# A change to a kernel

A Trainium2 kernel in raw Bass. Each change is traced through the code before it is run; then its result is given, and at the end why.

## The inputs

From the reference program:

~~~python
kernel_name = 'mk_xattn_ffn_d2_seqx_r8_52d185'
~~~

The reference program's inputs, by name, type and shape:

~~~text
x: float32 [4, 256, 256]
ctx_512: float32 [4, 256, 64]
mask_SxS2_bk1: bool [256, 256]
mask_BxS2_bf0: bool [4, 256]
L0_xattn_Wq: float32 [2048, 256]
L0_xattn_w_kc_q: float32 [16, 128, 192]
L0_xattn_w_kc_kv: float32 [16, 128, 64]
L0_xattn_W_qr: float32 [16, 192, 64]
L0_xattn_W_kr: float32 [16, 64, 64]
L0_xattn_Wo: float32 [256, 2048]
L0_ffn_w_fc: float32 [1024, 256]
L0_ffn_w_proj: float32 [256, 1024]
L1_xattn_Wq: float32 [64, 64]
L1_xattn_bq: float32 [64]
L1_xattn_Wk: float32 [64, 64]
L1_xattn_bk: float32 [64]
L1_ffn_w_router: float32 [256]
L1_ffn_b_router: float32 []
L1_ffn_norm1_w: float32 [256]
L1_ffn_wv: float32 [256, 256]
L1_ffn_bv: float32 [256]
L1_ffn_wo: float32 [256, 256]
L1_ffn_norm2_w: float32 [256]
L1_ffn_w_gate: float32 [256, 704]
L1_ffn_w_up: float32 [256, 704]
L1_ffn_w_down: float32 [704, 256]
~~~

## The kernel

This version passes the check below. Parts that the changes do not touch are left out, as marked.

~~~python
from contextlib import ExitStack
import concourse.bass as bass
from concourse import mybir
ALU = mybir.AluOpType
ACT = mybir.ActivationFunctionType
AX = mybir.AxisListType.X
F32 = mybir.dt.float32
F32R = mybir.dt.float32r
BF16 = mybir.dt.bfloat16
U16 = mybir.dt.uint16
U8 = mybir.dt.uint8
ABSMAX = bass.bass_isa.ReduceOp.absmax
P = 128
B, S, D = 4, 256, 256
TOK = B * S
NT = TOK // P
DK = D // P
H, K, DC, DCQ, R = 16, 128, 64, 192, 64
PAIRS = H // 2
RT = 2 * DCQ // P
CH = 512
FF0 = 4 * D
FT0 = FF0 // P
FF1 = 704
FT1 = -(-FF1 // P)
HK1 = 64
FP8_MAX = 448.0
# ... lines 28 to 41 stand in the diff
W8_PIECES = 2 * DK * FF0 // PIECE
C_WQ = 0
C_KCQ = C_WQ + 2 * D
C_KCKV = C_KCQ + 2 * DCQ
C_WO = C_KCKV + 2 * DC
# ... lines 47 to 50 left out
A_ID = 0
A_CT = A_ID + P
A_ST = A_CT + S
# ... lines 54 to 61 left out
def build(nc, x, ctx_t, ctx_n, blob, const_a, const_b, wq1_t, wk1_t, attn_mask, key_mask,
          w_fc_t, w_proj_t, small, w_router, wv_t, wo, w_gate, w_up, w_down, out):
    with ExitStack() as ctx:
        def sb(name, shape, dt=F32):
            return ctx.enter_context(nc.sbuf_tensor(name, shape, dt))
        def sem(name):
            return ctx.enter_context(nc.semaphore(name))
        xs = sb("xs", [P, NT, D])
        xn = sb("xn", [P, NT, D])
# ... lines 71 to 77 stand in the diff
        wkvo = sb("wkvo", [P, PAIRS, D])
        prob = [sb(f"prob_{i}", [P, 2, S]) for i in range(PROBS)]
        probT = [sb(f"probT_{i}", [P, 2, S]) for i in range(2)]
        negmax = sb("negmax", [P, 2, 2])
        rsum = sb("rsum", [P, PROBS, 2])
        rinv = sb("rinv", [P, PROBS, 2])
        ctxn = prob[PROBS - 1][:].rearrange("p a s -> p (a s)").rearrange("p (t d) -> p t d", t=NT)
        cT = sb("cT", [P, PAIRS, TOK])
# ... lines 86 to 90 left out
        stats = sb("stats", [P, NT, 6])
# ... lines 92 to 104 left out
        pad = ca[:, A_CT:A_CT + P]
        ones = ca[:, A_ST:A_ST + P]
        wcol = sb("wcol", [P, 1])
        wdiag = sb("wdiag", [P, 2])
        ws = sb("ws", [P, 2])
        wsi = sb("wsi", [P, 2])
        wsi20 = sb("wsi20", [P, 2])
        spread = sb("spread", [P, 3, NT])
# ... lines 113 to 117 left out
        with ExitStack() as loop_only:
            def part(name, shape, dt=F32R):
                return loop_only.enter_context(nc.sbuf_tensor(name, shape, dt))
# ... lines 121 to 146 left out
        wst = xn[:].rearrange("p t d -> p (t d)")
        wst2 = ctxT[:].rearrange("p a t -> p (a t)")
# ... lines 149 to 160 left out
        bank = [ctx.enter_context(nc.psum_tensor(f"bank{i}", [P, 512], F32)) for i in range(8)]
        pq, pu, pT, pW = bank[0], bank[2], bank[4], bank[7]
        pS, pV = [bank[1], bank[3]], [bank[5], bank[6]]
# ... lines 164 to 169 left out
        d_wqk1, d_fc, d_pr, d_ffn1, d_wvo, d_out = (sem(n) for n in
# ... lines 171 to 178 left out
        kv_turned, kv_ready, kv_parts, kva_ready = (sem(n) for n in
                                                    ("kv_turned", "kv_ready", "kv_parts", "kva_ready"))
        prep_ready, w1_high, w1_parts = sem("prep_ready"), sem("w1_high"), sem("w1_parts")
        wqk_high, wqk_parts = sem("wqk_high"), sem("wqk_parts")
        wkvo_ready = sem("wkvo_ready")
        turned_high, kv_high = sem("turned_high"), sem("kv_high")
        rot_ready, joined, rope_high = sem("rot_ready"), sem("joined"), sem("rope_high")
        rope_low = sem("rope_low")
        u_high, ctx1_here, q_ready = sem("u_high"), sem("ctx1_here"), sem("q_ready")
        u_ready, u_copied = sem("u_ready"), sem("u_copied")
        scores_ready, max_ready, probs_ready = sem("scores_ready"), sem("max_ready"), sem("probs_ready")
        probsT_ready, probsT_copied = sem("probsT_ready"), sem("probsT_copied")
        sum_turned, normed, pv_ready, cT_copied = sem("sum_turned"), sem("normed"), sem("pv_ready"), sem("cT_copied")
        attn_ready, x1_ready = sem("attn_ready"), sem("x1_ready")
        wmax_ready, wmax_turned, wdiag_ready = sem("wmax_ready"), sem("wmax_turned"), sem("wdiag_ready")
        wmax_here, wscale_ready, wcast_ready, w8_ready = (sem(n) for n in
# ... lines 195 to 214 left out
        ident = ca[:, A_ID:A_ID + P]
# ... lines 216 to 223 left out
        def w8_piece(j):
            half, lo = j // (W8_PIECES // 2), j % (W8_PIECES // 2) * PIECE
            dst = (wfc8, wpr8)[half][:].rearrange("p a b -> p (a b)")
            return half, (wst, wst2)[half][:, lo:lo + PIECE], dst[:, lo:lo + PIECE], \
                bf_m[:].rearrange("p a t -> p (a t)")[:, j % 4 * PIECE:(j % 4 + 1) * PIECE]
# ... lines 229 to 249 left out
        def _(sp):
# ... lines 251 to 261 left out
            sp.dma_start(wst.rearrange("p (k f) -> p k f", k=DK),
                         w_fc_t.rearrange("(k p) f -> p k f", p=P)).then_inc(d_fc, 16)
            sp.wait_ge(kv_ready, 1)
            sp.dma_start(wst2.rearrange("p (k f) -> p k f", k=FT0),
                         w_proj_t.rearrange("(k p) f -> p k f", p=P)).then_inc(d_pr, 16)
# ... lines 267 to 269 left out
            sp.wait_ge(prep_ready, PREPS * PAIRS)
            sp.dma_start(wg, w_gate.rearrange("(k p) f -> p k f", p=P)).then_inc(d_ffn1, 16)
            sp.dma_start(wu, w_up.rearrange("(k p) f -> p k f", p=P)).then_inc(d_ffn1, 16)
            sp.wait_ge(scores_ready, NUNIT * PAIRS)
# ... lines 274 to 292 left out
        def _(pool):
            steps = [0]
            def in_order(ins):
                steps[0] += 1
                ins.then_inc(pool_step, 1)
                pool.wait_ge(pool_step, steps[0])
            def power(n, a, b, o):
                pool.wait_ge(variance_ready, n)
# ... lines 301 to 307 stand in the diff
            def turn_keys(i, tab):
                t = ca[:, tab:tab + S].unsqueeze(1).to_broadcast([P, B, S])
                cv = ctxT[:, i, :].rearrange("p (b s) -> p b s", b=B)
                pool.tensor_tensor(cv, cv, t, ALU.mult).then_inc(kv_turned, 1)
            def join(n, z):
                pool.wait_ge(rot_ready, RT * n + 2 + z)
                low, up, rz = rots(n)
                if z:
                    pool.tensor_tensor(rz[:, 0, :], rz[:, 0, :], rz[:, 1, :], ALU.add).then_inc(joined, 1)
                else:
                    pool.tensor_tensor(low, low, up, ALU.add).then_inc(joined, 1)
            def norm_probs(n):
                pool.wait_ge(sum_turned, n + 1)
                p = prob[n % PROBS]
                pool.tensor_tensor(p[:], p[:], rinv[:, n % PROBS, :].unsqueeze(2).to_broadcast([P, 2, S]),
                                   ALU.mult).then_inc(normed, 1)
            turn_keys(0, A_CT)
            join(0, 0)
            join(0, 1)
            turn_keys(1, A_ST)
# ... lines 328 to 334 stand in the diff
            hd = DC // 2
            for a in range(2):
                pool.tensor_tensor(ka[:, :, a, :], cx[:, :, a, :], cosn[:, a, :].unsqueeze(1).to_broadcast([P, B, DC]),
                                   ALU.mult)
                for lo, other in ((0, hd), (hd, 0)):
                    ins = pool.tensor_tensor(kt[:, :, a, lo:lo + hd], cx[:, :, a, other:other + hd],
                                             sinn[:, a, lo:lo + hd].unsqueeze(1).to_broadcast([P, B, hd]), ALU.mult)
            in_order(ins)
            in_order(pool.tensor_tensor(kv_rows, kv_rows, kt.rearrange("p b a d -> p (b a) d"), ALU.add))
# ... lines 344 to 356 stand in the diff
            for b in range(B):
                mb = mbias[:, 2 * b:2 * b + 2, :]
                kb = ktmp[:, b * S:(b + 1) * S].unsqueeze(1).to_broadcast([P, 2, S])
                in_order(pool.tensor_scalar(mb, mA[:], MASKED, None, ALU.mult))
                ins = pool.tensor_tensor(mb, mb, kb, ALU.add)
            ins.then_inc(mbias_ready, 1)
            pool.wait_ge(d_small, 16)
            pool.wait_ge(rot_ready, ALLQ)
# ... lines 365 to 376 left out
            for t in range(NT):
                pool.tensor_scalar(xn[:, t, :], xs[:, t, :], negmean[:, t:t + 1], xscale[:, t:t + 1],
                                   ALU.add, ALU.mult).then_inc(v_ready, 1)
# ... lines 380 to 386 left out
            pool.tensor_tensor(qk1[:], xs[:], xn[:], ALU.add).then_inc(base_ready, 1)
        @block.scalar
        def _(act):
            def turned_copy(first, dst, done, parts):
                for n, i in enumerate(parts):
                    act.wait_ge(turned, first + n + 1)
                    act.copy(dst[:, i % 2, (i // 2) * CH:(i // 2 + 1) * CH], bank[4 + i][:]).then_inc(done, 1)
            def fold_copy(f, i):
                pW = fold_bank(f, i)
                act.wait_ge(prep_ready, PREPS * f + i + 1)
                if i < 2:
                    for to, src in w1_parts_of(w1[f % 2][0], i, pW):
                        ins = act.copy(to, src)
                    ins.then_inc(w1_high, 1)
                elif i == 2:
                    act.copy(wqk[f % 2][0][:], pW[:, 0:RT * P]).then_inc(wqk_high, 1)
                else:
                    act.copy(wkvo[:, f, :], pW[:, 0:D]).then_inc(wkvo_ready, 1)
# ... lines 405 to 409 left out
            def rope_high_xy(n):
                act.wait_ge(joined, 2 * n + 1)
                if n >= 2:
                    act.wait_ge(u_ready, RT * (n - 2) + 2)
                act.copy(qr[n % 2][0][:, 0:2, :], rots(n)[0]).then_inc(rope_high, 1)
            def rope_high_z(n):
                act.wait_ge(joined, 2 * n + 2)
                if n >= 2:
                    act.wait_ge(u_ready, RT * (n - 2) + 3)
                act.copy(qr[n % 2][0][:, 2, :], rots(n)[2][:, 0, :]).then_inc(rope_high, 1)
            def u_copy(n):
                act.wait_ge(u_ready, RT * (n + 1))
                if n >= 2:
                    act.wait_ge(scores_ready, NUNIT // 2 * (n - 1))
                for h in range(2):
                    lo, hi = h * DC, (h + 1) * DC
                    ins = act.copy(uT[n % 2][lo:hi, h, :], pu[lo:hi, :])
                ins.then_inc(u_high, 1)
            fold_copy(0, 3)
            fold_copy(1, 0)
            rope_high_xy(0)
            rope_high_z(0)
            fold_copy(1, 1)
            act.wait_ge(kv_ready, 1)
            act.copy(kvT[0][:], ktmp[:]).then_inc(kv_high, 1)
            rope_high_xy(1)
# ... lines 436 to 479 stand in the diff
                    act.activation(steps_x[:, t, :], xn[:, t, :], ACT.Abs, scale=2.0 ** 20).then_inc(m_ready, 1)
            def x8T_copies(c):
                act.wait_ge(x8T_ready, c + 1)
                for k in range(DK):
                    act.copy(x8T[:, k, c * CH:(c + 1) * CH],
                             bank[4 + 2 * c + k][:].bitcast(BF16)[:, 0:CH]).then_inc(x8T_copied, 1)
# ... lines 486 to 491 left out
            for i in range(2):
                for c in range(2):
                    n = 2 * i + c
                    act.wait_ge(qk_ready, n + 1)
                    act.activation(proj1[:, i, c * CH:(c + 1) * CH], bank[4 + n][0:HK1, :], ACT.Identity,
                                   bias=sm[0:HK1, M_BQ + i:M_BQ + i + 1]).then_inc(qk_copied, 1)
# ... lines 498 to 501 left out
            for n in range(2 * FT0):
                z_square(n)
                if n in QK_AFTER:
                    b = QK_AFTER.index(n)
                    act.wait_ge(qk_ready, 4 + b + 1)
                    act.activation(qk1[:, 2 * b:2 * b + 2, :].rearrange("p a s -> p (a s)"), bank[4 + b][:], ACT.Copy,
                                   scale=float(HK1) ** -0.5).then_inc(qk_copied, 1)
            act.wait_ge(hscale_ready, 1)
            act.wait_ge(w8_ready, W8_PIECES)
            act.wait_ge(mbias_ready, 1)
            act.wait_ge(z2_ready, 2 * FT0)
            for t in range(NT):
# ... lines 514 to 519 left out
                act.activation(v, r, ACT.Copy, scale=sc[:, 0:1]).then_inc(square_ready, 1)
            for k in range(DK):
                act.wait_ge(vo_ready, k + 1)
                act.activation(wvo[:, k, :], bank[k][:, 0:D], ACT.Copy,
                               scale=sm[:, M_N1 + k:M_N1 + k + 1]).then_inc(vo_copied, 1)
            act.wait_ge(vo_ready, 3)
            act.copy(bvo, bank[2][:, 0:D]).then_inc(vo_copied, 1)
            def softmax(c):
                act.wait_ge(gated_ready, c + 1)
                for t in range(4 * c, 4 * c + 4):
                    act.activation(xn[:, t, :], xn[:, t, :], ACT.Exp, bias=c_m[:, t:t + 1],
                                   accum_out=ssq[:, t:t + 1]).then_inc(soft_ready, 1)
# ... lines 532 to 553 left out
        def _(dve):
            steps = [0]
            def in_order(ins):
                steps[0] += 1
                ins.then_inc(dve_step, 1)
                dve.wait_ge(dve_step, steps[0])
# ... lines 560 to 578 left out
            def w1_low(f, i):
                dve.wait_ge(w1_high, 2 * f + i + 1)
                for (to, src), (high, _) in zip(w1_parts_of(w1[f % 2][1], i, fold_bank(f, i)),
                                                w1_parts_of(w1[f % 2][0], i, fold_bank(f, i))):
                    ins = dve.tensor_tensor(to, src, high.bitcast(F32), ALU.subtract)
                ins.then_inc(w1_parts, 1)
            def wqk_low(f):
                dve.wait_ge(wqk_high, f + 1)
                dve.tensor_tensor(wqk[f % 2][1][:], fold_bank(f, 2)[:, 0:RT * P], wqk[f % 2][0][:].bitcast(F32),
                                  ALU.subtract).then_inc(wqk_parts, 1)
            def turned_low(i):
                dst = (i % 2, slice((i // 2) * CH, (i // 2 + 1) * CH))
# ... lines 591 to 597 left out
            def rope(m):
                n, r = m // RT, m % RT
                low, up, rz = rots(n)
                dve.wait_ge(q_ready, m + 1)
                src = q_bank(m)
                if r == 0:
                    if n >= 2:
                        dve.wait_ge(rope_low, 2 * n - 1)
                    dve.tensor_tensor(tokens(low[:, 0, :]), tokens(src[:]), angles(cosq, 0), ALU.mult)
                    ins = dve.tensor_tensor(tokens(low[:, 1, :]), tokens(src[:]), angles(sinq, 0), ALU.mult)
                elif r == 1:
                    dve.tensor_tensor(tokens(up[:, 0, :]), tokens(src[:]), angles(sinq, 1), ALU.mult)
                    ins = dve.tensor_tensor(tokens(up[:, 1, :]), tokens(src[:]), angles(cosq, 1), ALU.mult)
                else:
                    if n >= 2:
                        dve.wait_ge(rope_low, 2 * n)
                    dve.tensor_tensor(tokens(rz[:, 0, :]), tokens(src[:]), angles(cosq, 2), ALU.mult)
                    for lo, to in ((0, DC), (DC, 0)):
                        ins = dve.tensor_tensor(tokens(rz[to:to + DC, 1, :]), tokens(src[lo:lo + DC, :]),
                                                angles(sinq, 2, lo, lo + DC), ALU.mult)
                ins.then_inc(rot_ready, 1)
            def rope_lows(n, half):
                dve.wait_ge(rope_high, 2 * n + half + 1)
                r = slice(0, 2) if half == 0 else slice(2, 3)
                src = rots(n)[0] if half == 0 else rots(n)[2][:, 0:1, :]
                dve.tensor_tensor(qr[n % 2][1][:, r, :], src, qr[n % 2][0][:, r, :].bitcast(F32),
                                  ALU.subtract).then_inc(rope_low, 1)
# ... lines 625 to 633 left out
            dve.tensor_copy(ident16[:], ident).then_inc(ident16_ready, 1)
# ... lines 635 to 642 left out
            def u_low(n):
                dve.wait_ge(u_high, n + 1)
                for h in range(2):
                    lo, hi, other = h * DC, (h + 1) * DC, (1 - h) * DC
                    ins = dve.tensor_tensor(uT[n % 2][other:other + DC, h, :], pu[lo:hi, :],
                                            uT[n % 2][lo:hi, h, :].bitcast(F32), ALU.subtract)
                ins.then_inc(u_copied, 1)
# ... lines 650 to 655 left out
            rope(4)
            rope_lows(0, 1)
            dve.wait_ge(kv_turned, 2)
            dve.tensor_tensor(ktmp[:], ctxT[:, 0, :], ctxT[:, 1, :], ALU.add).then_inc(kv_ready, 1)
            w1_low(1, 1)
            dve.wait_ge(kv_high, 1)
            dve.tensor_tensor(kvT[1][:], ktmp[:], kvT[0][:].bitcast(F32), ALU.subtract).then_inc(kv_parts, 1)
            u_low(0)
# ... lines 664 to 734 stand in the diff
            dve.tensor_scalar(negmean[:], mean, -1.0, None, ALU.mult)
            dve.tensor_tensor(spread[:, 0, :], spread[:, 0, :], mean, ALU.subtract)
            in_order(dve.tensor_tensor(spread[:, 1, :], mean, spread[:, 1, :], ALU.subtract))
            in_order(dve.tensor_tensor(spread[:, 2, :], spread[:, 0, :], spread[:, 1, :], ALU.max))
            newton(2, rstd)
            in_order(dve.tensor_tensor(spread[:, 0, :], spread[:, 2, :], rstd[:], ALU.mult))
            dve.tensor_reduce(pad[:, 0:1], spread[:, 0, :], AX, ALU.max).then_inc(pad_ready, 1)
# ... lines 742 to 744 left out
            dve.tensor_scalar(cast[:, 0:1], sc[:, 4:5], FP8_MAX * 1e-6, row0, ALU.max, ALU.mult).then_inc(cast_ready, 1)
# ... lines 746 to 748 left out
            dve.wait_ge(w8_ready, W8_PIECES)
            dve.tensor_scalar(xscale[:], rstd[:], sc[:, 3:4], None, ALU.mult).then_inc(inv_ready, 1)
            for t in range(NT):
# ... lines 752 to 754 left out
                dve.scalar_tensor_tensor(out=x8[:, t, :], in0=steps_x[:, t, :], scalar=1.5 * 2.0 ** 14, in1=xn[:, t, :],
                                         op0=ALU.max, op1=ALU.subtract).then_inc(x8_ready, 1)
            for n in range(2 * FT0):
                c, ft = n // FT0, n % FT0
                dve.wait_ge(z_ready, n + 1)
                dve.tensor_scalar(relu[:, ft, c * CH:(c + 1) * CH], bank[n % 4][:], 0.0, 0.0, ALU.max, ALU.max,
                                  accum_out=zmax[:, n:n + 1]).then_inc(z_copied, 1)
            dve.wait_ge(z_copied, 2 * FT0)
            dve.wait_ge(everywhere, 1)
            dve.tensor_reduce(pad[:, 0:1], zmax[:], AX, ALU.max).then_inc(pad_ready, 1)
# ... lines 765 to 775 left out
            dve.tensor_scalar(cast[:, 2:3], sc[:, 6:7], ws[:, 1:2], row0, ALU.mult, ALU.mult).then_inc(cast_ready, 1)
            dve.wait_ge(everywhere, 2)
            dve.tensor_copy(sc[:, 0:3], bank[3][:, 0:3]).then_inc(hscale_ready, 1)
# ... lines 779 to 785 left out
            half = NT // 2
# ... lines 787 to 875 left out
            for n in range(2 * FT1):
# ... lines 877 to 886 left out
                if n == 4:
                    dve.wait_ge(d_router, 16)
                    for t in range(NT):
                        ins = dve.scalar_tensor_tensor(out=wst2[:, t * D:(t + 1) * D], in0=xn[:, t, :], scalar=1.0,
                                                       in1=wr[:], op0=ALU.mult, op1=ALU.mult,
                                                       accum_out=score[:, t:t + 1])
# ... lines 893 to 895 left out
                if 0 <= t:
                    dve.wait_ge(base_ready, 1)
                    dve.tensor_tensor(atbuf(t), atbuf(t), qk1[:, t, :], ALU.add).then_inc(base_added, 1)
# ... lines 899 to 905 left out
        def _(pe):
# ... lines 907 to 916 left out
                pe.matmul(o, a[0], b[1], start=False, stop=False)
                return pe.matmul(o, a[1], b[0], start=False, stop=stop)
            def prep(f, i):
                if i == 0:
                    pe.wait_ge(d_blob[f % NBLOB], 16 * (f // NBLOB + 1))
# ... lines 922 to 933 stand in the diff
                    o = pW[:, 0:2 * DCQ].rearrange("p (u h n) -> p u h n", u=2, h=2)
                    for h in range(2):
                        ins = pe.matmul(o[:, :, h, :], w_view(f, C_WQ, D)[:, h, i * P:(i + 1) * P],
                                        w_view(f, C_KCQ, DCQ)[:, h, :].rearrange("p (u n) -> p u n", u=2),
                                        start=True, stop=True)
                elif i == 2:
# ... lines 940 to 948 left out
            def latent_q(m):
                f, c, r = m // QSTEPS, m % QSTEPS // RT, m % RT
                if m % QSTEPS == 0:
                    pe.wait_ge(w1_parts, 2 * f + 2)
                if m in (0, RT):
                    pe.wait_ge(turned_copied, 2 * c + 2)
                if m > QSTEPS:
                    pe.wait_ge(rot_ready, m)
                elif m == QSTEPS:
                    pe.wait_ge(rot_ready, 1)
                for k in range(DK):
                    ins = product(q_bank(m)[:], [w[:, k, r * P:(r + 1) * P] for w in w1[f % 2]],
                                  [w[:, k, c * CH:(c + 1) * CH] for w in xnT], k == 0, k == DK - 1)
                ins.then_inc(q_ready, 1)
            def latent_u(n, r):
                f = n // 2
                pe.wait_ge(rope_low, 2 * n + r // 2 + 1)
                if r == 0:
                    pe.wait_ge(wqk_parts, f + 1)
                    if n:
# ... lines 969 to 977 stand in the diff
                else:
                    pe.wait_ge(rot_ready, 2 + n)
                for st in range(2):
                    at = (b % 2) * S + st * P
                    for i in range(2):
# ... lines 983 to 990 stand in the diff
                else:
                    pe.wait_ge(rot_ready, QSTEPS)
                for lt in range(2):
                    for st in range(2):
# ... lines 995 to 1013 stand in the diff
            turn(0, lambda t: xn[:, t, :], norm_ready, 0, (0, 1))
            prep(0, 2)
            turn(0, lambda t: xn[:, t, :], norm_ready, 0, (2, 3))
            for m in range(RT):
                latent_q(m)
            prep(0, 3)
            prep(1, 0)
            for m in range(RT, QSTEPS):
                latent_q(m)
            prep(1, 1)
            for r in range(RT):
# ... lines 1025 to 1083 stand in the diff
                pe.wait_ge(cast_ready, n)
                pe.matmul(bank[n + 1][:, 0:w], ones, cast[:, 0:w], start=True, stop=True).then_inc(everywhere, 1)
            def turn_x8(c):
                for t in range(4 * c, 4 * c + 4):
                    pe.wait_ge(x8_ready, t + 1)
                    for k in range(DK):
                        ins = pe.transpose(bank[4 + 2 * c + k][:].bitcast(BF16)[:, t % 4 * P:(t % 4 + 1) * P],
# ... lines 1091 to 1113 left out
            pe.wait_ge(w8_ready, W8_PIECES)
# ... lines 1115 to 1235 left out
    cut = P - HALF
# ... lines 1237 to 1264 left out
~~~

## The check

Each version is built for the chip and then run in the instruction-level simulator with its race detector on. The run must end, and the outputs must be finite and agree with the reference within bounds. A version can fail by a data race, a semaphore race, a deadlock, NaN or inf, wrong values, a read of memory that it has not written, or a refusal by the build. The simulator fills memory that was never written with NaN and refuses most reads of bytes that still belong to an earlier tile. The race detector takes semaphore waits and drains, with what follows from them, as order. Queue order serves between TensorE's matmuls and transposes, except in the row-tile case below; on another engine it does not order a compute instruction's write after an earlier compute instruction's read, whatever the distance. It also counts as data races, when nothing orders them, two engines on one PSUM bank and 32-partition quadrant, reads included; two matmuls from different row tiles of one tiling mode into one bank and quadrant; and two Pool instructions in which different Q7 cores both read or both write the same 16 partitions, the cores being counted from each operand's start partition. A wait on an engine's compute instruction covers its earlier compute instructions. Most reads of SBUF or PSUM bytes last written under another tensor's name are refused, padding included.

## Change 1, to the kernel above

~~~diff
--- before.py
+++ after.py
@@ -28,14 +28,30 @@
 MASKED = -1.5e38
 NUNIT = 2 * B
 SLOTS = 12
-OUT_BANK = (0, 7, 2, 1, 3, 4, 5, 6)
-EARLY = 3
+OUT_BANK = (0, 7, 2, 1)
+AHEAD = 4
 PREPS = 4
 PROBS = 3
 QK_AFTER = (4, 6, 11, 13)
 QSTEPS = 2 * RT
 ALLQ = PAIRS * QSTEPS
 GROUPS = 2 * PAIRS
+STEP = SLOTS // 2
+UNIT_AT = {0: 0, 1: 1, 3: 2, 4: 3}
+TURN_AFTER = 3
+CONTEXT_AT = 17
+LAST = STEP * (GROUPS - 1) + CONTEXT_AT + 3
+LAST_PAIR = SLOTS * PAIRS
+PREP_AT = (1, 5, 7, 11)
+def unit_at(s):
+    n, k = s // STEP - 2, UNIT_AT.get(s % STEP)
+    return 4 * n + k if k is not None and 0 <= n < GROUPS else None
+def batch_at(s):
+    n, late = divmod(s - CONTEXT_AT, STEP // 2)
+    return n if late == 0 and 0 <= n < B * PAIRS else None
+def last_pair_at(s):
+    n, late = divmod(s - LAST_PAIR - 7, STEP // 2)
+    return n if late == 0 and 0 <= n < B else None
 HALF = DCQ // 2
 Q_BANK = (0, 1, 3, 4, 5, 6)
 PIECE = 512
@@ -71,7 +87,7 @@
         ca = sb("ca", [P, CA])
         cb = sb("cb", [P, CB])
         ctxT = sb("ctxT", [P, 2, TOK])
-        kva = sb("kva", [P, (2 * NT + 1) * DC])
+        kva = sb("kva", [P, NT, DC])
         ktmp = sb("ktmp", [P, TOK])
         blobs = sb("blobs", [P, NBLOB * BLOB])
         wb = [blobs[:, i * BLOB:(i + 1) * BLOB] for i in range(NBLOB)]
@@ -301,7 +317,6 @@
                 pool.tensor_tensor(o, a, b, ALU.pow).then_inc(power_ready, 1)
             in_order(pool.memset(minus_half[:], -0.5))
             pool.memset(cast[:], 0.0)
-            in_order(pool.memset(kva[:], 0.0))
             power(1, c_ve[:], minus_half[:], c_y[:])
             pool.wait_ge(d_ca, 16)
             pool.wait_ge(d_ctx, 32)
@@ -328,7 +343,7 @@
             join(1, 0)
             kt = bf_m[:].rearrange("p a t -> p (a t)").bitcast(F32)[:, 0:NT * DC].rearrange("p (b a d) -> p b a d", b=B, a=2)
             cx = ctxn.rearrange("p (b a) d -> p b a d", b=B)
-            kv_rows = kva[:, DC:].rearrange("p (t d) -> p t d", t=NT)[:, :, 0:DC]
+            kv_rows = kva[:]
             ka = kv_rows.rearrange("p (b a) d -> p b a d", b=B)
             cosn = ca[:, A_CN:A_CN + 2 * DC].rearrange("p (a d) -> p a d", a=2)
             sinn = ca[:, A_SN:A_SN + 2 * DC].rearrange("p (a d) -> p a d", a=2)
@@ -344,13 +359,12 @@
             pool.memset(ones, 1.0)
             pool.memset(pad, 0.0).then_inc(kva_ready, 1)
             join(1, 1)
-            for it in range(1, PAIRS + 1):
-                for slot in range(SLOTS):
-                    m = QSTEPS * it + slot // 2
-                    if 2 <= slot <= NUNIT + 1:
-                        norm_probs(NUNIT * (it - 1) + slot - 2)
-                    if slot % 2 == 1 and m < ALLQ and m % RT:
-                        join(m // RT, m % RT - 1)
+            for s in range(SLOTS, LAST + 1):
+                m = s // 2
+                if unit_at(s - 1) is not None:
+                    norm_probs(unit_at(s - 1))
+                if s % 2 == 1 and m < ALLQ and m % RT:
+                    join(m // RT, m % RT - 1)
             pool.wait_ge(d_mask, 32)
             in_order(pool.tensor_scalar(ktmp[:].rearrange("p (b s) -> p b s", b=B), mK[:], MASKED, None,
                                         ALU.mult))
@@ -436,44 +450,44 @@
             u_copy(0)
             fold_copy(1, 2)
             fold_copy(1, 3)
-            for it in range(1, PAIRS + 1):
-                f, g = it, it - 1
-                for slot in range(SLOTS):
-                    m = QSTEPS * it + slot // 2
-                    if 4 <= slot <= NUNIT + 3:
-                        n = NUNIT * g + slot - 4
-                        act.wait_ge(probsT_ready, n + 1)
-                        if n >= 2:
-                            act.wait_ge(pv_ready, n - 1)
-                        act.copy(probT[n % 2][:].rearrange("p a s -> p (a s)"), pT[:]).then_inc(probsT_copied, 1)
-                    if 1 <= slot <= NUNIT:
-                        n = NUNIT * g + slot - 1
-                        act.wait_ge(max_ready, n + 1)
-                        if n >= PROBS:
-                            act.wait_ge(probsT_ready, n - PROBS + 1)
-                        elif n == PROBS - 1:
-                            act.wait_ge(kva_ready, 1)
-                        for st in range(2):
-                            ins = act.activation(prob[n % PROBS][:, st, :], pS[n % 2][:, st * S:(st + 1) * S], ACT.Exp,
-                                                 bias=negmax[:, n % 2, st:st + 1],
-                                                 accum_out=rsum[:, n % PROBS, st:st + 1])
-                        ins.then_inc(probs_ready, 1)
-                    if slot % 2 == 0 and m < ALLQ and m % RT == 2:
-                        rope_high_xy(m // RT)
-                    if slot % 2 == 0 and m < ALLQ + RT and m % RT == 0:
-                        rope_high_z(m // RT - 1)
-                    if slot % 2 == 1 and m % RT == 1 and m // RT - 1 < GROUPS:
-                        u_copy(m // RT - 1)
-                    if f + 1 < PAIRS and slot in (2, 4, 6, 8):
-                        fold_copy(f + 1, slot // 2 - 1)
-                    if 3 <= it < 3 + W8_PIECES // 2 and slot in (0, 11):
-                        j = 2 * (it - 3) + slot // 11
-                        half, src, _, step = w8_piece(j)
-                        act.wait_ge(wscale_ready, 1)
-                        if j >= 4:
-                            act.wait_ge(w8_ready, j - 3)
-                        act.activation(step, src, ACT.Abs, scale=wsi20[:, half:half + 1])
-                        act.activation(src, src, ACT.Copy, scale=wsi[:, half:half + 1]).then_inc(wcast_ready, 1)
+            for s in range(SLOTS, LAST + 1):
+                m, f, slot = s // 2, s // SLOTS, s % SLOTS
+                n = unit_at(s - TURN_AFTER - 1)
+                if n is not None:
+                    act.wait_ge(probsT_ready, n + 1)
+                    if n >= 2:
+                        act.wait_ge(pv_ready, n // 2)
+                    act.copy(probT[n % 2][:].rearrange("p a s -> p (a s)"), pT[:]).then_inc(probsT_copied, 1)
+                n = unit_at(s)
+                if n is not None:
+                    act.wait_ge(max_ready, n + 1)
+                    if n >= PROBS:
+                        act.wait_ge(probsT_ready, n - PROBS + 1)
+                    elif n == PROBS - 1:
+                        act.wait_ge(kva_ready, 1)
+                    for st in range(2):
+                        ins = act.activation(prob[n % PROBS][:, st, :], pS[n % 2][:, st * S:(st + 1) * S], ACT.Exp,
+                                             bias=negmax[:, n % 2, st:st + 1],
+                                             accum_out=rsum[:, n % PROBS, st:st + 1])
+                    ins.then_inc(probs_ready, 1)
+                if s % 2 == 0 and m < ALLQ and m % RT == 2:
+                    rope_high_xy(m // RT)
+                if s % 2 == 0 and m < ALLQ + RT and m % RT == 0:
+                    rope_high_z(m // RT - 1)
+                if s % 2 == 1 and m % RT == 1 and m // RT - 1 < GROUPS:
+                    u_copy(m // RT - 1)
+                if slot - 1 in PREP_AT and f + 1 < PAIRS:
+                    fold_copy(f + 1, PREP_AT.index(slot - 1))
+                if slot == 0 and 2 <= f < PAIRS:
+                    fold_copy(f, 3)
+                if 3 <= f < 3 + W8_PIECES // 2 and slot in (5, 11):
+                    j = 2 * (f - 3) + slot // 11
+                    half, src, _, step = w8_piece(j)
+                    act.wait_ge(wscale_ready, 1)
+                    if j >= 4:
+                        act.wait_ge(w8_ready, j - 3)
+                    act.activation(step, src, ACT.Abs, scale=wsi20[:, half:half + 1])
+                    act.activation(src, src, ACT.Copy, scale=wsi[:, half:half + 1]).then_inc(wcast_ready, 1)
             def step_sizes(c):
                 for t in range(4 * c, 4 * c + 4):
                     act.wait_ge(v_ready, t + 1)
@@ -664,71 +678,77 @@
             rope_lows(1, 0)
             rope(5)
             wqk_low(1)
-            for it in range(1, PAIRS + 1):
-                f, g = it, it - 1
-                for slot in range(SLOTS):
-                    m = QSTEPS * it + slot // 2
-                    if 1 <= slot <= NUNIT:
-                        n = NUNIT * g + slot - 1
-                        dve.wait_ge(scores_ready, n + 1)
-                        if n >= 2:
-                            dve.wait_ge(probs_ready, n - 1)
-                        dve.tensor_reduce(negmax[:, n % 2, :], pS[n % 2][:].rearrange("p (a s) -> p a s", a=2), AX, ALU.max,
-                                          negate=True).then_inc(max_ready, 1)
-                    if 2 <= slot <= NUNIT + 1:
-                        n = NUNIT * g + slot - 2
-                        dve.wait_ge(probs_ready, n + 1)
-                        dve.reciprocal(rinv[:, n % PROBS, :], rsum[:, n % PROBS, :]).then_inc(sum_turned, 1)
-                    if slot % 2 == 0 and m % RT == 2 and m // RT - 1 < GROUPS:
-                        u_low(m // RT - 1)
-                    if slot % 2 == 0 and m < ALLQ:
-                        rope(m)
-                    if slot % 2 == 1 and m < ALLQ and m % RT == 2:
-                        rope_lows(m // RT, 0)
-                    if slot % 2 == 1 and m < ALLQ + RT and m % RT == 0:
-                        rope_lows(m // RT - 1, 1)
-                    if slot >= 5 and slot % 2 == 1 and (slot - 5) // 2 < B:
-                        b = (slot - 5) // 2
-                        dve.wait_ge(pv_ready, NUNIT * g + 2 * b + 2)
-                        dve.tensor_copy(cT[:, g, b * S:(b + 1) * S], pV[b % 2][:, 0:S]).then_inc(cT_copied, 1)
-                    if f + 1 < PAIRS and slot in (2, 4):
-                        w1_low(f + 1, slot // 2 - 1)
-                    if f + 1 < PAIRS and slot == 6:
-                        wqk_low(f + 1)
-                    if it == 1 and slot == 10:
-                        dve.wait_ge(d_fc, 16)
-                        dve.wait_ge(kva_ready, 1)
-                        dve.tensor_reduce(pad[:, 0:1], wst, AX, ALU.max, apply_absolute_value=True)\
-                            .then_inc(wmax_ready, 1)
-                    if it == 1 and slot == 11:
-                        dve.wait_ge(d_pr, 16)
-                        dve.tensor_reduce(pad[:, 1:2], wst2, AX, ALU.max, apply_absolute_value=True)\
-                            .then_inc(wmax_ready, 1)
-                    if it == 2 and slot == 10:
-                        dve.wait_ge(wmax_turned, 1)
-                        in_order(dve.tensor_reduce(wcol[:], pW[:, 0:P], AX, ALU.max))
-                        dve.tensor_scalar(wdiag[:], ident[:, 0:2], wcol[:], None, ALU.mult).then_inc(wdiag_ready, 1)
-                    if it == 3 and slot == 0:
-                        dve.wait_ge(wmax_here, 1)
-                        in_order(dve.tensor_scalar(ws[:], pW[:, P:P + 2], 1.0 / FP8_MAX, 1e-6, ALU.mult, ALU.max))
-                        in_order(dve.reciprocal(wsi[:], ws[:]))
-                        dve.tensor_scalar(wsi20[:], wsi[:], 2.0 ** 20, None, ALU.mult).then_inc(wscale_ready, 1)
-                    if 3 <= it < 4 + W8_PIECES // 2 and slot in (1, 3):
-                        j = 2 * (it - 3) - (slot == 1)
-                        if 0 <= j < W8_PIECES:
-                            _, src, dst, step = w8_piece(j)
-                            dve.wait_ge(wcast_ready, j + 1)
-                            in_order(dve.scalar_tensor_tensor(out=src, in0=step, scalar=1.5 * 2.0 ** 14, in1=src,
-                                                              op0=ALU.max, op1=ALU.subtract))
-                            dve.scalar_tensor_tensor(out=dst, in0=step, scalar=1.5 * 2.0 ** 14, in1=src,
-                                                     op0=ALU.max, op1=ALU.subtract).then_inc(w8_ready, 1)
-            for t in range(NT):
-                dve.wait_ge(attn_ready, t + 1)
-                dve.tensor_tensor(xs[:, t, :], bank[OUT_BANK[t]][:, 0:D], xs[:, t, :], ALU.add).then_inc(x1_ready, 1)
-                dve.wait_ge(x1_ready, t + 1)
-                dve.bn_stats(stats[:, t, :], xs[:, t, :])
-                dve.tensor_reduce(spread[:, 0, t:t + 1], xs[:, t, :], AX, ALU.max)
-                ins = dve.tensor_reduce(spread[:, 1, t:t + 1], xs[:, t, :], AX, ALU.min)
+            def x1_tiles(i):
+                t = 2 * i
+                dve.wait_ge(attn_ready, i + 1)
+                dve.tensor_tensor(xs[:, t:t + 2, :].rearrange("p t d -> p (t d)"), bank[OUT_BANK[i]][:],
+                                  xs[:, t:t + 2, :].rearrange("p t d -> p (t d)"), ALU.add).then_inc(x1_ready, 1)
+                dve.wait_ge(x1_ready, i + 1)
+                for a in range(2):
+                    dve.bn_stats(stats[:, t + a, :], xs[:, t + a, :])
+                dve.tensor_reduce(spread[:, 0, t:t + 2], xs[:, t:t + 2, :], AX, ALU.max)
+                return dve.tensor_reduce(spread[:, 1, t:t + 2], xs[:, t:t + 2, :], AX, ALU.min)
+            for s in range(SLOTS, LAST + 1):
+                m, f, slot = s // 2, s // SLOTS, s % SLOTS
+                n = unit_at(s)
+                if n is not None:
+                    dve.wait_ge(scores_ready, n + 1)
+                    if n >= 2:
+                        dve.wait_ge(probs_ready, n - 1)
+                    dve.tensor_reduce(negmax[:, n % 2, :], pS[n % 2][:].rearrange("p (a s) -> p a s", a=2), AX, ALU.max,
+                                      negate=True).then_inc(max_ready, 1)
+                n = unit_at(s - 1)
+                if n is not None:
+                    dve.wait_ge(probs_ready, n + 1)
+                    dve.reciprocal(rinv[:, n % PROBS, :], rsum[:, n % PROBS, :]).then_inc(sum_turned, 1)
+                if s % 2 == 0 and m < ALLQ:
+                    rope(m)
+                if s % 2 == 0 and m % RT == 2 and m // RT - 1 < GROUPS:
+                    u_low(m // RT - 1)
+                if s % 2 == 1 and m < ALLQ and m % RT == 2:
+                    rope_lows(m // RT, 0)
+                if s % 2 == 1 and m < ALLQ + RT and m % RT == 0:
+                    rope_lows(m // RT - 1, 1)
+                if f + 1 < PAIRS and slot - 2 in PREP_AT[:2]:
+                    w1_low(f + 1, PREP_AT.index(slot - 2))
+                if f + 1 < PAIRS and slot - 2 == PREP_AT[2]:
+                    wqk_low(f + 1)
+                n = batch_at(s)
+                if n is not None:
+                    g, b = n // B, n % B
+                    dve.wait_ge(pv_ready, n + 1)
+                    dve.tensor_copy(cT[:, g, b * S:(b + 1) * S], pV[b % 2][:, 0:S]).then_inc(cT_copied, 1)
+                if f == 1 and slot == 9:
+                    dve.wait_ge(d_fc, 16)
+                    dve.wait_ge(kva_ready, 1)
+                    dve.tensor_reduce(pad[:, 0:1], wst, AX, ALU.max, apply_absolute_value=True)\
+                        .then_inc(wmax_ready, 1)
+                if f == 2 and slot == 3:
+                    dve.wait_ge(d_pr, 16)
+                    dve.tensor_reduce(pad[:, 1:2], wst2, AX, ALU.max, apply_absolute_value=True)\
+                        .then_inc(wmax_ready, 1)
+                if f == 2 and slot == 10:
+                    dve.wait_ge(wmax_turned, 1)
+                    in_order(dve.tensor_reduce(wcol[:], pW[:, 0:P], AX, ALU.max))
+                    dve.tensor_scalar(wdiag[:], ident[:, 0:2], wcol[:], None, ALU.mult).then_inc(wdiag_ready, 1)
+                if f == 2 and slot == 11:
+                    dve.wait_ge(wmax_here, 1)
+                    in_order(dve.tensor_scalar(ws[:], pW[:, P:P + 2], 1.0 / FP8_MAX, 1e-6, ALU.mult, ALU.max))
+                    in_order(dve.reciprocal(wsi[:], ws[:]))
+                    dve.tensor_scalar(wsi20[:], wsi[:], 2.0 ** 20, None, ALU.mult).then_inc(wscale_ready, 1)
+                if 3 <= f < 4 + W8_PIECES // 2 and slot in (1, 7):
+                    j = 2 * (f - 3) - (slot == 1)
+                    if 0 <= j < W8_PIECES:
+                        _, src, dst, step = w8_piece(j)
+                        dve.wait_ge(wcast_ready, j + 1)
+                        in_order(dve.scalar_tensor_tensor(out=src, in0=step, scalar=1.5 * 2.0 ** 14, in1=src,
+                                                          op0=ALU.max, op1=ALU.subtract))
+                        dve.scalar_tensor_tensor(out=dst, in0=step, scalar=1.5 * 2.0 ** 14, in1=src,
+                                                 op0=ALU.max, op1=ALU.subtract).then_inc(w8_ready, 1)
+                i = last_pair_at(s - 2)
+                if i is not None:
+                    ins = x1_tiles(i)
+            ins = x1_tiles(B - 1)
             in_order(ins)
             aggregate(2)
             mean = mv[:, :, 0]
@@ -922,12 +942,12 @@
                 pW = fold_bank(f, i)
                 if i == 0 and f:
                     pe.wait_ge(wkvo_ready, f)
-                    if f == 4:
-                        pe.wait_ge(wscale_ready, 1)
                 elif i in (1, 2) and f:
                     pe.wait_ge(w1_parts, 2 * f + i)
                 elif i == 3 and f:
                     pe.wait_ge(wqk_parts, f + 1)
+                    if f == 3:
+                        pe.wait_ge(wscale_ready, 1)
                 elif i == 3:
                     pe.wait_ge(turned_copied, 4)
                 if i < 2:
@@ -969,9 +989,8 @@
                         pe.wait_ge(u_copied, n)
                 product(pu[:], [w[:, r * P:(r + 1) * P] for w in wqk[f % 2]],
                         [w[:, r, :] for w in qr[n % 2]], r == 0, r == RT - 1).then_inc(u_ready, 1)
-            def scores(g, k):
-                b, h = k // 2, k % 2
-                n = NUNIT * g + k
+            def scores(n):
+                g, b, h = n // NUNIT, n % NUNIT // 2, n % 2
                 pe.wait_ge(u_copied, 2 * g + b // 2 + 1)
                 if n >= 2:
                     pe.wait_ge(probs_ready, n - 1)
@@ -983,8 +1002,7 @@
                         ins = pe.matmul(pS[n % 2][:, st * S:(st + 1) * S], uT[b // 2][:, h, at:at + P],
                                         kvT[i][:, b * S:(b + 1) * S], start=(i == 0), stop=(i == 1))
                 ins.then_inc(scores_ready, 1)
-            def turn_probs(g, k):
-                n = NUNIT * g + k
+            def turn_probs(n):
                 pe.wait_ge(normed, n + 1)
                 if n:
                     pe.wait_ge(probsT_copied, n)
@@ -995,19 +1013,36 @@
                         ins = pe.transpose(pT[:, lt * S + st * P:lt * S + (st + 1) * P],
                                            prob[n % PROBS][:, st, lt * P:(lt + 1) * P], ident)
                 ins.then_inc(probsT_ready, 1)
-            def context(g, k):
-                b, h = k // 2, k % 2
-                n = NUNIT * g + k
-                pe.wait_ge(probsT_copied, n + 1)
-                if h == 0 and B * g + b >= 2:
-                    pe.wait_ge(cT_copied, B * g + b - 1)
+            def context(n):
+                b = n % B
+                pe.wait_ge(probsT_copied, 2 * n + 2)
+                if n >= 2:
+                    pe.wait_ge(cT_copied, n - 1)
                 for lt in range(2):
-                    ins = pe.matmul(pV[b % 2][:, 0:S], kva[:, (2 * (2 * b + lt) + 1 - h) * DC:(2 * (2 * b + lt) + 1 - h) * DC + P],
-                                    probT[n % 2][:, lt, :], start=(h == 0 and lt == 0), stop=(h == 1 and lt == 1))
+                    for h in range(2):
+                        ins = pe.matmul(pV[b % 2][h * DC:(h + 1) * DC, 0:S], kva[:, 2 * b + lt, :], probT[h][:, lt, :],
+                                        start=(lt == 0), stop=(lt == 1))
                 ins.then_inc(pv_ready, 1)
             def project(t, f):
-                return pe.matmul(bank[OUT_BANK[t]][:, 0:D], cT[:, f, t * P:(t + 1) * P], wkvo[:, f, :],
-                                 start=(f == 0), stop=(f == PAIRS - 1))
+                return pe.matmul(bank[OUT_BANK[t // 2]][:, t % 2 * D:(t % 2 + 1) * D], cT[:, f, t * P:(t + 1) * P],
+                                 wkvo[:, f, :], start=(f == 0 and t % 2 == 0), stop=(f == PAIRS - 1 and t % 2 == 1))
+            def project_ahead(n):
+                t, f = n // (PAIRS - 1), n % (PAIRS - 1)
+                if f == 0:
+                    pe.wait_ge(cT_copied, B * (PAIRS - 1) + t // 2 + 1 - B)
+                if n == 0:
+                    pe.wait_ge(rot_ready, ALLQ)
+                    pe.wait_ge(wkvo_ready, PAIRS)
+                if f == 0 and t == 4:
+                    pe.wait_ge(u_copied, GROUPS)
+                if f == 0 and t == 6:
+                    pe.wait_ge(probs_ready, NUNIT * PAIRS - 1)
+                project(t, f)
+            def project_last(i):
+                pe.wait_ge(cT_copied, B * (PAIRS - 1) + i + 1)
+                for t in (2 * i, 2 * i + 1):
+                    ins = project(t, PAIRS - 1)
+                ins.then_inc(attn_ready, 1)
             prep(0, 0)
             prep(0, 1)
             pe.wait_ge(d_ca, 16)
@@ -1025,59 +1060,50 @@
                 latent_u(0, r)
             prep(1, 2)
             prep(1, 3)
-            for it in range(1, PAIRS + 1):
-                f, g = it, it - 1
-                for slot in range(SLOTS):
-                    m = QSTEPS * it + slot // 2
-                    if 1 <= slot <= NUNIT:
-                        if it == 1 and slot == 1:
-                            pe.wait_ge(kv_parts, 1)
-                        scores(g, slot - 1)
-                    if slot % 2 == 0 and m < ALLQ:
-                        latent_q(m)
-                    if slot % 2 == 1 and m // RT - 1 < GROUPS:
-                        n = m // RT - 1
-                        if m % RT == 0:
-                            latent_u(n, 0)
-                        elif m % RT == 1:
-                            latent_u(n, 1)
-                            latent_u(n, 2)
-                    if it == PAIRS and 1 <= slot:
-                        for n in range(2 * slot - 2, min(2 * slot, EARLY * (PAIRS - 1))):
-                            t, pair = n // (PAIRS - 1), n % (PAIRS - 1)
-                            if n == 0:
-                                pe.wait_ge(cT_copied, B * (PAIRS - 1))
-                                pe.wait_ge(rot_ready, ALLQ)
-                                pe.wait_ge(wkvo_ready, PAIRS)
-                            if t == 2:
-                                pe.wait_ge(u_copied, 2 * PAIRS)
-                            project(t, pair)
-                    if 4 <= slot <= NUNIT + 3:
-                        if it == 1 and slot == 4:
-                            pe.wait_ge(kva_ready, 1)
-                        context(g, slot - 4)
-                    if f + 1 < PAIRS and slot in (1, 3, 5, 7):
-                        prep(f + 1, (slot - 1) // 2)
-                    if it == 2 and slot == 9:
-                        pe.wait_ge(wmax_ready, 2)
-                        pe.wait_ge(wkvo_ready, it + 2)
-                        pe.transpose(pW[:, 0:P], pad, ident).then_inc(wmax_turned, 1)
-                    if it == 2 and slot == 11:
-                        pe.wait_ge(wdiag_ready, 1)
-                        pe.matmul(pW[:, P:P + 2], ones, wdiag[:], start=True, stop=True).then_inc(wmax_here, 1)
-                    if 3 <= slot <= NUNIT + 2:
-                        turn_probs(g, slot - 3)
-            pe.wait_ge(wkvo_ready, PAIRS)
-            for t in range(NT):
-                pe.wait_ge(cT_copied, B * (PAIRS - 1) + t // 2 + 1)
-                if t == EARLY:
-                    pe.wait_ge(probs_ready, NUNIT * PAIRS)
-                    pe.wait_ge(probsT_copied, NUNIT * PAIRS)
-                for f in range(PAIRS):
-                    if t >= EARLY or f == PAIRS - 1:
-                        ins = project(t, f)
-                ins.then_inc(attn_ready, 1)
-            pe.wait_ge(x1_ready, NT)
+            for s in range(SLOTS, LAST + 1):
+                m, f, slot = s // 2, s // SLOTS, s % SLOTS
+                if unit_at(s) is not None:
+                    if unit_at(s) == 0:
+                        pe.wait_ge(kv_parts, 1)
+                    scores(unit_at(s))
+                if s % 2 == 0 and m < ALLQ:
+                    latent_q(m)
+                if s % 2 == 1 and m // RT - 1 < GROUPS:
+                    n = m // RT - 1
+                    if m % RT == 0:
+                        latent_u(n, 0)
+                    elif m % RT == 1:
+                        latent_u(n, 1)
+                        latent_u(n, 2)
+                if f == 3 and slot == 0:
+                    prep(3, 3)
+                if slot in PREP_AT and f + 1 < PAIRS and (f, slot) != (2, 11):
+                    prep(f + 1, PREP_AT.index(slot))
+                if f == 2 and slot == 10:
+                    pe.wait_ge(wmax_ready, 2)
+                    pe.wait_ge(wqk_parts, f + 2)
+                    pe.transpose(pW[:, 0:P], pad, ident).then_inc(wmax_turned, 1)
+                if f == 2 and slot == 11:
+                    pe.wait_ge(wdiag_ready, 1)
+                    pe.matmul(pW[:, P:P + 2], ones, wdiag[:], start=True, stop=True).then_inc(wmax_here, 1)
+                if s >= LAST_PAIR:
+                    for n in range(AHEAD * (s - LAST_PAIR), AHEAD * (s - LAST_PAIR + 1)):
+                        if n < 6 * (PAIRS - 1):
+                            project_ahead(n)
+                if s > LAST - AHEAD:
+                    for n in range(AHEAD * (s - LAST + AHEAD - 1), AHEAD * (s - LAST + AHEAD)):
+                        if n < 2 * (PAIRS - 1):
+                            project_ahead(6 * (PAIRS - 1) + n)
+                if last_pair_at(s) is not None:
+                    project_last(last_pair_at(s))
+                if batch_at(s) is not None:
+                    if batch_at(s) == 0:
+                        pe.wait_ge(kva_ready, 1)
+                    context(batch_at(s))
+                if unit_at(s - TURN_AFTER) is not None:
+                    turn_probs(unit_at(s - TURN_AFTER))
+            project_last(B - 1)
+            pe.wait_ge(x1_ready, B)
             def largest_everywhere(n, w):
                 pe.wait_ge(pad_ready, n)
                 pe.transpose(bank[n - 1][:, 0:P], pad, ident).then_inc(turned_max, 1)
~~~

### Trace

1. Hunks in order.
 - Constants: `OUT_BANK` has 4 entries; `STEP`, `LAST`, `LAST_PAIR`, `PREP_AT` and the helpers `unit_at`, `batch_at`, `last_pair_at` are new.
 - `kva` shrinks from 17*64 to `[P, NT, DC]`; its memset goes; `kv_rows` becomes `kva[:]`.
 - Pool loop: `norm_probs` and `join` are rescheduled over `s`.
 - ACT loop: probT copies, Exp, rope highs, `fold_copy` and the w8 steps; the probT wait becomes `pv_ready` n // 2.
 - DVE loop: maxima, reciprocals, `rope` now before `u_low`, cT copies, weight maxima, w8, and `x1_tiles` moved inside.
 - PE `prep`: the `wscale_ready` wait moves to (3,3).
 - PE `scores`, `turn_probs`, `context`, `project`: new indices, `context` on half-partition outputs, two tiles per output bank.
 - PE loop: `project_ahead`, `project_last`, and final wait `x1_ready` B.

2. Constants by hand. PAIRS = 8, GROUPS = 16, RT = 3, QSTEPS = 6, ALLQ = 48, SLOTS = 12, STEP = 6. `LAST = STEP * (GROUPS - 1) + CONTEXT_AT + 3` = 90 + 17 + 3 = 110. LAST_PAIR = 96. Every loop is `range(SLOTS, LAST + 1)`, so s = 12 to 110. Units: s = 12, 13, 15, 16 give 0 to 3; s = 102, 103, 105, 106 give 60 to 63. Batches: s = 17 + 3n, n = 31 at s = 110. All 64 units and 32 batches fall inside the range.

3. Is `kva` fully written without its memset? `ka` covers b, a and all DC columns by a product, and `in_order(pool.tensor_tensor(kv_rows, kv_rows, ...))` adds over the same 512 columns. No padding remains to read. `pool.memset(minus_half[:], -0.5)` keeps its own in_order before `power`; the cast memset precedes later Pool increments. This closes.

4. Does `context` still compute both heads? h = 0 writes pV partitions 0 to 63, h = 1 writes 64 to 127, both with all 128 contraction rows. Each start clears only its own quadrants, as the Trainium skill's PSUM page gives the zero region per bank and written quadrants. The two outputs are column tiles, not row tiles. Unit 2n + h lies in `probT[h]`, and `probsT_copied` 2n + 2 covers both. The ACT copy of unit 2 waits `pv_ready` 1, which is context(0). `context(n)` waits `cT_copied` n - 1, freeing the bank used by batch n - 2. Closed.

5. First trips for a circular wait. s = 12: scores(0), max, Exp. s = 13: reciprocal(0), norm_probs(0). s = 15: turn_probs(0). s = 16: ACT copies unit 0, PE turns unit 1. s = 17: ACT copies unit 1, PE runs context(0). Each source sits at an earlier s or needs no later item. `rope(8)` at s = 16 waits `rope_low` 4, given by rope_lows(1,1) at s = 13, so its swap with u_low(1) does not cross. scores(4) at s = 18 needs `u_copied` 2, from s = 16.

6. Fold bank and weight scale, f = 2 and 3. prep(3,0), (3,1), (3,2) run at slots 1, 5, 7; copies follow at 2, 6, 8; lows at 3, 7, 9. The transpose into pW at slot 10 waits `wqk_parts` 4, which wqk_low(3) gives. Slot 11 ends in `wscale_ready`. prep(3,3) at s = 36 waits `wqk_parts` 4 and `wscale_ready` 1, and ACT's fold_copy(3,3) is also at s = 36. prep(4,0) waits `wkvo_ready` 4. pW has one user at a time.

7. w8 pieces: W8_PIECES = 8. ACT makes j = 0 at f = 3 slot 5, j = 1 at slot 11, up to j = 7 at f = 6 slot 11. DVE takes j = 0 at f = 3 slot 7 and j = 7 at f = 7 slot 1. All eight are used.

8. Output banks. `project` starts only for f = 0 and even t. The odd tile's first matmul finds its bits clear after the even tile's start and overwrites, matching the PSUM rule in the Trainium skill. Before bank 0, PE waits `rot_ready` 48; bank 7, `wkvo_ready` 8; bank 2, `u_copied` 16 at s = 103; bank 1, `probs_ready` 63, the last even unit 62. Pair 6 of batch t // 2 is covered by `cT_copied` 25 + t // 2. n = 0 to 41 run at s = 96 to 106; the last 14 run at s = 107 to 110.

9. `project_last` trips on PE: `last_pair_at(s)` divides s - 103 by 3, so s = 103 gives 0, 106 gives 1, 109 gives 2. The call `project_last(B - 1)` after the loop gives 3. Cover: `cT_copied` 29 from batch 28 at s = 101, 30 from s = 104, 31 from s = 107, 32 from s = 110. `attn_ready` reaches 4.

10. Does DVE make the matching four `x1_tiles` calls? The line is `i = last_pair_at(s - 2)`. i = 0 needs s = 105, i = 1 needs s = 108, i = 2 needs s - 2 = 109, so s = 111. The loop ends at s = 110, where s - 2 = 108 gives divmod(5, 3) = (1, 2) and None. After the loop only `ins = x1_tiles(B - 1)` runs, which is i = 3. Call i = 2 is never issued.

11. Consequence in semaphore values. `x1_ready` is raised once per `x1_tiles`: 1 at i = 0, 2 at i = 1, 3 at i = 3. Inside the i = 3 call, `dve.wait_ge(x1_ready, i + 1)` asks for 4 immediately after the third increment. The printed increment on `x1_ready` is the only one its DVE tile code makes, and DVE cannot go further to produce another. PE likewise stands at `pe.wait_ge(x1_ready, B)`, asking for 4. DVE never reaches `pad_ready`, so the later phases cannot start.

12. Weighing. The half-partition `context` outputs, the shared fold bank and the packed output banks all close. The missing trip at s = 111 holds on every schedule and leaves DVE waiting for a fourth increment that no issued tile call supplies. The skipped tiles 4 and 5 would also spoil values and leave statistics unwritten, but the wait is met first. Left-out waits on `attn_ready`, `pv_ready` or `x1_ready` cannot be seen and do not alter this. The forecast is a hang at the end of the attention phase.

Verdict before the run: it deadlocks (chance of passing: 3 in 100).

### Result

The version deadlocked.

~~~text
DeadlockException: Deadlock detected!
simulate(): machine quiescent with 41 timeline(s) still parked — deadlock:
  core 0 I-1099: parked on SemWait { wait: SyncWait { sync_type: semaphore, id: 124, ant_name: Some("qk_ready"), wait_mode: sem_ge_imm, wait_value: Some(1), wait_reg: None }, receive_overhead_ns: 8 }
  core 0 I-2141: parked on SemWait { wait: SyncWait { sync_type: semaphore, id: 157, ant_name: Some("x1_ready"), wait_mode: sem_ge_imm, wait_value: Some(4), wait_reg: None }, receive_overhead_ns: 7 }
[cut]
~~~

## Trying a fix

Step 10 found it: the wait for `x1_ready` 4 at I-2141 is left by the missing `x1_tiles(2)`; the `qk_ready` wait is downstream. The message is cut. The repair must supply that call; placing it before `x1_tiles(B - 1)` leaves the loop schedule intact.

~~~diff
--- before.py
+++ after.py
@@ -749,4 +749,5 @@
                 if i is not None:
                     ins = x1_tiles(i)
+            x1_tiles(B - 2)
             ins = x1_tiles(B - 1)
             in_order(ins)
~~~

The four calls raise `x1_ready` to 4, each meeting its own wait. `x1_tiles(2)` needs `attn_ready` 3, which `project_last(2)` gives at s = 109 without needing a later DVE item, since its `cT_copied` 31 comes at s = 107. Statistics and `xs` are then complete for all eight tiles. The remaining risk is a race or wrong value in the later phases that the hang hid; the banks traced leave little room for one. Chance of passing: 88 in 100.

The patched version passed the check.

The run confirms that the missing call ends the hang and that the rest of the version then passes the check; nothing was run on a chip. The patch cures the fault: it supplies the missing residual add and statistics for tiles 4 and 5 and loosens no wait. It gives up no part of the change. Extending DVE's loop to s = 111 would be another place to mend, untested here. The lines that raise `qk_ready` are left out, so that its wait is downstream was inferred; the pass bears it out.

## Why change 1 failed

The deciding rule comes from the code: a wait passes only once the increments add up to the count it names, so calls placed by a shifted index have to be counted on both engines. Before the change, PE and DVE each ran `for t in range(NT)` after the main loop, so no trip could fall past its end. A chip would hang too: the Trainium skill's page on debugging hangs names unsatisfiable semaphore waits as a cause.

The trace in hindsight. The forecast was right, by the true cause: step 10 decided it, and step 11 matches the message. Step 6's remark that "pW has one user at a time" rests on `fold_bank`, whose lines are left out. The pass also bears out, in the simulator, what steps 4 and 8 held of `context` and the packed output banks.

To carry over. When a loop's work is placed by a shifted index such as `last_pair_at(s - 2)`, list the trips each engine actually issues up to the loop's last value, add the calls after the loop, and compare that count with every wait on the semaphore.
